# A change to a kernel

A Trainium2 kernel in raw Bass. Each change is traced through the code before it is run; then its result is given, and at the end why.

## The inputs

From the reference program:

~~~python
kernel_name = 'mk_early_fusion_d1_tok_img256_r4_9b449a'
~~~

The reference program's inputs, by name, type and shape:

~~~text
x: float32 [128, 64, 64, 1]
txt: float32 [128, 32, 64]
L0_tok_p_w: float32 [3, 32]
L0_tok_p_b: float32 [32]
L0_tok_fw1: float32 [4, 32, 32, 12, 12, 2]
L0_tok_fw2: float32 [4, 32, 32, 12, 12, 2]
L0_tok_w_w: float32 [4, 32, 32]
L0_tok_w_b: float32 [4, 32]
L0_tok_bn_g: float32 [4, 32]
L0_tok_bn_b: float32 [4, 32]
L0_tok_q_w: float32 [32, 1]
L0_tok_q_b: float32 [1]
L0_attn_E: float32 [64, 256]
L0_attn_Dx: float32 [256, 64]
L0_attn_Dy: float32 [256, 64]
L0_ffn_Wr: float32 [64, 8]
L0_ffn_W1s: float32 [64, 256]
L0_ffn_b1s: float32 [256]
L0_ffn_W2s: float32 [256, 64]
L0_ffn_b2s: float32 [64]
L0_ffn_W1p: float32 [8, 64, 256]
L0_ffn_b1p: float32 [8, 256]
L0_ffn_W2p: float32 [8, 256, 64]
L0_ffn_b2p: float32 [8, 64]
~~~

## The kernel

This version passes the check below. Parts that the changes do not touch are left out, as marked.

~~~python
from contextlib import ExitStack
import numpy as np
import concourse.bass as bass
from concourse import mybir
F32 = mybir.dt.float32
ALU = mybir.AluOpType
ACT = mybir.ActivationFunctionType
AX = mybir.AxisListType
P = 128
S = 64
C = 32
G = P // C
PX = S * S
M1 = M2 = 12
# ... lines 15 to 19 left out
NB = 18
NP = 8
# ... lines 22 to 24 left out
ACC = DCZ + 2
def shape_constants():
# ... lines 27 to 48 left out
    for g in range(G):
        for s in range(2):
            for a2 in range(2):
                for r in range(4):
                    for b in range(4):
                        p, x = 32 * g + 16 * a2 + 4 * r + b, 16 * r + 4 * (2 * s + a2) + b
                        c, sn = np.cos(ang * x * kx), np.sin(ang * x * kx)
                        for k in range(2):
                            cols, part = slice(16 * k, 16 * k + M1), slice(M1 * k, M1 * k + M1)
                            im = slice(32 + 16 * k, 32 + 16 * k + M1)
# ... lines 59 to 71 left out
    last_px = np.zeros((G, C, 8, 32))
    for g in range(G):
        for m in range(8):
            last_px[g, :, m, 4 * m + g] = 1.0
    last_sp = np.kron(np.eye(G, C), np.ones((C, 1)))
    lin = np.linspace(0.0, 1.0, S, dtype=np.float32)
    planes = np.stack([np.broadcast_to(lin[:, None], (S, S)), np.broadcast_to(lin[None], (S, S)), np.ones((S, S))])
    px = planes.reshape(3, 4, 4, 4, S).transpose(0, 2, 1, 3, 4).reshape(3, PX)
    ft = np.fft.fft2(planes.astype(f))[:, kx.astype(int)][..., :M2]
    ft = np.stack([ft.real, ft.imag], 0).reshape(2, 3, 2, M1, 2, 6).transpose(2, 0, 1, 4, 3, 5)
# ... lines 82 to 102 left out
def walk(eng, n, body, head=2):
# ... lines 104 to 118 left out
class Semaphores:
    def __init__(self, ctx, nc):
        def sem(name):
            return ctx.enter_context(nc.semaphore(name))
# ... lines 123 to 140 left out
        self.sp_ready = sem("sp_ready")
# ... lines 142 to 154 left out
        self.t_ready = sem("t_ready")
# ... lines 156 to 163 left out
        self.aggr = sem("aggr")
        self.pe_step = sem("pe_step")
# ... lines 166 to 175 left out
        self.ev_v = sem("ev_v")
# ... lines 177 to 180 left out
        self.wall_in = sem("wall_in")
        self.gw_done = sem("gw_done")
        self.gw_ready = sem("gw_ready")
# ... lines 184 to 189 left out
        self.lx_ready_v = sem("lx_ready_v")
# ... lines 191 to 195 left out
        self.mixw_in = sem("mixw_in")
        self.ms_done = sem("ms_done")
        self.sx_done = sem("sx_done")
        self.n_step = sem("n_step")
# ... lines 200 to 206 left out
        self.lx_ready = sem("lx_ready")
# ... lines 208 to 216 left out
    def __init__(self, eng, sem, base=0):
        self.eng, self.sem, self.base, self.n = eng, sem, base, 0
# ... lines 219 to 222 left out
def transform_y(nc, K, ps, vt):
    for t in range(2):
        for a in range(4):
            for g in range(G):
# ... lines 227 to 230 left out
def transform_x(nc, K, ps, at):
    for s in range(2):
        for t in range(2):
            for j in range(2):
                for g in range(G):
# ... lines 236 to 240 left out
def turn_pixels(nc, vt, px, half, pair):
    def cols(t):
        return t[:, 2 * pair:2 * pair + 2, CH * half:CH * half + CH]
    return nc.vector.transpose(cols(vt), cols(px.rearrange("p (g m) -> p g m", g=G)))
def turn_rows(nc, at, ps, s):
    return nc.vector.transpose(at[:, s], ps[:, 2 * s:2 * s + 2].rearrange("p a (x c) -> p c a x", c=C))
def turn_modes(nc, sp, ps):
    return nc.vector.transpose(sp[:, :, :, :], ps[:, :, 0:6 * C].rearrange("p g (c k) -> p g k c", k=6))
PIECES = 16
def turn_weights(eng, done, K, piece, earlier=None):
    w, tmp, base = K["mixw"], K["mixtmp"], 3 * (piece if earlier is None else earlier)
    k, t = piece // PIECES, piece % PIECES
    rows = slice(64 * k + C, 64 * k + 2 * C)
    size = C * MODES // PIECES
# ... lines 255 to 262 left out
def load_weights(eng, done, K, fw, layer, block):
    k = block // 2
    src = fw[k][layer].rearrange("i o x y r -> i (o x y) r")
    eng.dma_start(K["mixw"][C * block:C * block + C], src).then_inc(done, 16)
# ... lines 267 to 269 left out
def image_phase(nc, sems, K, images, isp, fw, d):
    s = sems
    size, folds = C * MODES // PIECES, 2 * C * MODES // CH
    with ExitStack() as ctx:
        px = ctx.enter_context(nc.sbuf_tensor("im_u", [P, PX], F32))
        vt = ctx.enter_context(nc.sbuf_tensor("im_vt", [P, G, 1024], F32))
        at = ctx.enter_context(nc.sbuf_tensor("im_at", [P, 2, C, 32], F32))
        sp = ctx.enter_context(nc.sbuf_tensor("im_sp", [P, G, 6, 32], F32))
        spx = ctx.enter_context(nc.sbuf_tensor("im_spx", [P, G, KX, 6], F32))
        flat = K["xm"][:, 0:PX]
        mid = K["xm"][:, PX:3 * PX].rearrange("p (q m) -> p q m", q=2)
        ps = ctx.enter_context(nc.psum_tensor("im_ps", [P, 2, 4, CH], F32))
        gram, wflat = K["gram"], K["mixw"][:, :, :].rearrange("p m r -> p (m r)")
        block = ctx.enter_context(nc.Block())
        def load_image(eng, a, done):
            img = images.rearrange("(g c) (r a b) y -> a c g r (b y)", g=G, r=4, a=4)
            for g in range(G):
                eng.dma_start(px[C * a:C * a + C, 1024 * g:1024 * g + 1024].rearrange("p (r m) -> p r m", r=4), img[a][:, g]).then_inc(done, 16)
        def store_spectra(eng, j, done):
            for k in range(2):
                for ri in range(2):
                    rows = slice(64 * j + C * ri, 64 * j + C * ri + C)
                    eng.dma_start(isp[k, ri, j].rearrange("(g c) m -> c g m", g=G),
                                  spx[rows, :, M1 * k:M1 * k + M1].rearrange("p g x k -> p g (x k)")).then_inc(done, 16)
        @block.sync
        def _(eng):
            load_image(eng, 0, s.u_in0)
            load_image(eng, 1, s.u_in0)
            load_weights(eng, s.w_in, K, fw, 0, 1)
            load_weights(eng, s.w_tmp, K, fw, 0, 3)
            load_weights(eng, s.next_in, K, fw, 0, 0)
            load_weights(eng, s.next_in, K, fw, 0, 2)
            eng.dma_start(flat, images.rearrange("b x y -> b (x y)")).then_inc(s.in_a, 16)
            eng.dma_start(mid, d["grid_mid"].rearrange("(o q) m -> o q m", o=1).broadcast_to([P, 2, PX])).then_inc(s.in_b, 16)
            eng.wait_ge(s.sp_ready, 3)
# ... lines 305 to 308 left out
        def _(pool):
            pool.wait_ge(s.w_tmp, 16)
            for piece in range(PIECES):
                turn_weights(pool, s.mix_high, K, PIECES + piece, piece)
        @block.scalar
        def _(act):
# ... lines 315 to 321 left out
            with nc.allow_non_contiguous_dma("lifting weights, 128 words a piece"):
# ... lines 323 to 327 left out
            act.wait_ge(s.sp_ready, 3)
# ... lines 329 to 334 left out
            for n in range(folds):
                act.wait_ge(s.pw_done, n + 1)
                nc.scalar.copy(wflat[:, CH * n:CH * n + CH], ps[:, 0, n % 4, :]).then_inc(s.pw_ready, 1)
            act.wait_ge(s.sp_out1, 64)
        @block.vector
        def _(dve):
            def pieces(first, last):
                for piece in range(first, last):
                    turn_weights(dve, s.w_fix, K, piece)
            for t in ("lift_mix", "lift_px", "wbd"):
                nc.vector.memset(K[t][:], 0.0).then_inc(s.yo_zero, 1)
            nc.vector.memset(K["xm"][:, 2 * HALF * K["images"]:], 0.0).then_inc(s.aggr, 1)
            nc.vector.memset(K["one"][:, :], 1.0).then_inc(s.aggr, 1)
# ... lines 348 to 358 left out
            turn_modes(nc, sp, ps[:, 1]).then_inc(s.sp_ready, 1)
            dve.wait_ge(s.sp_ready, 1)
            for k in range(2):
                nc.vector.tensor_copy(spx[:, :, M1 * k:M1 * k + M1, :],
                                      sp[:, :, :, 16 * k:16 * k + M1].rearrange("p g k x -> p g x k")).then_inc(s.sp_ready, 1)
            pieces(6, PIECES)
# ... lines 365 to 388 left out
def spectra(K):
    B = K["images"]
    return K["xm"][:, 0:2 * HALF * B].rearrange("p (k h x b) -> p k h x b", k=6, h=2, x=M1)
def mix_buffers(K, ps, scratch):
    def bank_pairs(t):
        return t.rearrange("p (n k) c -> p n k c", n=2)
    return {"yb": bank_pairs(ps[:, 0]), "zb": bank_pairs(ps[:, 1]), "junk": scratch[:, 0:4 * CH].rearrange("p (q c) -> p q c", q=4),
            "zc": scratch[0:C, 4 * CH:4 * CH + P],
            "wv": K["mixw"][:, :, :].rearrange("p (o x y) r -> p x y r o", o=C, x=M1)}
# ... lines 398 to 400 left out
def mix_parameters(eng, s, K, par, layer):
    for g in range(G):
        rows = slice(C * g, C * g + C)
        for name in ("w_b", "bn_g", "bn_b"):
            eng.dma_start(K[name][rows, :], par[name][layer].rearrange("(c o) -> c o", o=1)).then_inc(s.par_in, 16)
def channel_weights(eng, s, K, par, layer, slot, done):
    for g in range(G):
        rows = slice(C * g, C * g + C)
        eng.dma_start(K["wbd"][rows, slot, rows], par["w_w"][layer]).then_inc(done, 16)
def dense_weights(eng, s, K, par, layer):
    for q in range(4):
        src = par["w_w"][layer].rearrange("c (o d) -> c o d", o=1).broadcast_to([C, G, C])
        eng.dma_start(K["wall"][C * q:C * q + C, :].rearrange("p (o d) -> p o d", o=G), src).then_inc(s.wall_in, 16)
def mix_scalar(nc, act, s, K, M, first, raw):
    if first:
        view, PB = spectra(K), K["images"] // NP
        act.wait_ge(s.const_in, 128 * 2)
        for p in range(NP):
            act.wait_ge((s.in_a, s.in_b)[p % 2], 64 * (p // 2 + 1))
            nc.scalar.copy(view[:, :, 1, :, PB * p:PB * p + PB], raw[:, p % 2, 1].rearrange("p b (x k) -> p k x b", k=6)).then_inc(s.xm_a, 1)
    act.wait_ge(s.s_ready, 1)
    acc, junk, yb = K["acc"], M["junk"], M["yb"]
    for n in range(NB):
        nb = n % 2
        act.wait_ge(s.mix_done, n + 1)
        nc.scalar.copy(unit(K, n, 0), yb[:, nb, 0]).then_inc(s.ev_a, 1)
# ... lines 427 to 430 left out
        nc.scalar.activation(junk[:, 0, lo:CH], yb[:, nb, 0, lo:CH], ACT.Square,
                             accum_out=acc[:, Y2 + 2 * n:Y2 + 2 * n + 1]).then_inc(s.ms_done, 1)
        if n == 0:
            nc.scalar.activation(junk[64:P, 0, 0:P], yb[64:P, 0, 0, 0:P], ACT.Square,
                                 accum_out=acc[64:P, Y2 + 2 * NB:Y2 + 2 * NB + 1]).then_inc(s.st_done, 1)
        at_least(act, s.ms_done, 2 * n)
        act.wait_ge(s.ev_v, n + 1)
        nc.scalar.activation(junk[:, 1, :], unit(K, n, 1), ACT.Square,
                             accum_out=acc[:, Y2 + 2 * n + 1:Y2 + 2 * n + 2]).then_inc(s.ms_done, 1)
def mix_vector(nc, dve, s, K, M, first, raw):
    ve = nc.vector
    B = K["images"]
    acc, dc, junk, zc, yb, zb, view = K["acc"], K["dc"], M["junk"], M["zc"], M["yb"], M["zb"], spectra(K)
    ve.memset(acc[:, :], 0.0).then_inc(s.s_ready, 1)
    if first:
        PB = B // NP
# ... lines 447 to 449 left out
        ve.tensor_copy(K["pwbd"][:, :], zb[:, 0, 1, 0:P]).then_inc(s.pw_ready, 1)
        dve.wait_ge(s.pw_done, 2)
        ve.tensor_copy(K["pst"][:, :], zb[:, 1, 1, 0:4]).then_inc(s.pw_ready, 1)
        dve.wait_ge(s.const_in, 128 * 2)
# ... lines 454 to 462 stand in the diff
                                       1.0, 0.0, ALU.mult, ALU.add, acc[rows, at:at + 1])
    for n in range(NB):
        nb = n % 2
        dve.wait_ge(s.mix_done, n + 1)
        ve.tensor_copy(unit(K, n, 1), yb[:, nb, 1]).then_inc(s.ev_v, 1)
# ... lines 468 to 471 left out
        product(n, 0, slice(P if n == 0 else 0, CH), slice(0, P), YZ + 2 * n).then_inc(s.zt_done, 1)
        if n == 0:
            product(n, 0, slice(0, P), slice(64, P), YZ + 2 * NB).then_inc(s.step, 1)
            ve.tensor_copy(zc[:, :], zb[0:C, 0, 0, 0:P]).then_inc(s.step, 1)
            dve.wait_ge(s.step, 2)
            ve.tensor_tensor_reduce(dc[:, :], zc[:, :], zc[:, :], 1.0, 0.0, ALU.mult, ALU.add,
                                    acc[0:C, DCZ + first:DCZ + first + 1]).then_inc(s.step, 1)
            dve.wait_ge(s.step, 3)
            ve.tensor_tensor(dc[:, :], zc[:, :], unit(K, 0, 0)[0:C, 0:P], ALU.add).then_inc(s.step, 1)
        dve.wait_ge(s.ev_v, n + 1)
# ... lines 482 to 484 left out
        product(n, 1, slice(0, CH), slice(0, P), YZ + 2 * n + 1).then_inc(s.zt_done, 1)
        if n == 4:
            dve.wait_ge(s.zt_done, 10)
            for x in range(1, M1):
# ... lines 489 to 491 left out
                ve.tensor_tensor_reduce(junk[0:64, 3, at:at + B], view[0:64, 0, 0, x], view[0:64, 0, 1, M1 - x], 1.0, 0.0,
                                        ALU.mult, ALU.add, acc[0:64, PAIR + x - 1:PAIR + x]).then_inc(s.step, 1)
def mix_tensor(nc, pe, s, K, M, first):
    yb, zb, wv, view = M["yb"], M["zb"], M["wv"], spectra(K)
    if first:
        pe.wait_ge(s.w_in, 64)
        nc.tensor.matmul(zb[:, 0, 1, 0:P], K["lift_px"][:, :], K["wbd"][:, 0, :], start=True, stop=True).then_inc(s.pw_done, 1)
        nc.tensor.matmul(zb[:, 1, 1, 0:4], K["wbd"][:, 0, :], K["lift_st"][:, :], start=True, stop=True).then_inc(s.pw_done, 1)
        pe.wait_ge(s.pw_ready, 2)
# ... lines 501 to 515 stand in the diff
        for j in range(2):
            for r in range(2):
                for k in range(2):
                    rows = slice(64 * k + C * r, 64 * k + C * r + C)
                    at = 64 * j + C * r
                    ins = nc.tensor.matmul(zb[at:at + C, nb, k, :], zw[rows, rows], unit(K, n, j)[rows], start=True, stop=True)
# ... lines 522 to 526 left out
        for x4 in range(4):
            x = 4 * xq + x4
            for j in range(2):
                for r in range(2):
                    for k in range(2):
                        rows = slice(64 * k, 64 * k + 64)
                        at = 64 * j + C * r
# ... lines 534 to 540 stand in the diff
    c = Chain(dve, s.n_step)
    c.then(ve.tensor_tensor(w[:, :], K["acc"][:, :], K["wtab"][:, :], ALU.mult))
    c.then(ve.tensor_reduce(t[:, 0:1], w[:, :], AX.X, ALU.add))
    c.then(ve.bn_stats(st[:, 0:6], K["dc"][:, :]))
    c.then(ve.bn_aggr(st[:, 6:8], st[:, 0:6]))
    if first:
        gram, pst = K["gram"], K["pst"]
        c.then(ve.memset(ones[:, :], 1.0))
        c.then(ve.tensor_tensor(t[:, 1:2], gram[:, 3:4], gram[:, 3:4], ALU.mult))
# ... lines 550 to 555 stand in the diff
    if first:
        c.then(ve.tensor_tensor(t[:, 9:10], pst[:, 0:1], t[:, 5:6], ALU.mult))
        for q in range(2):
            c.then(ve.tensor_tensor(t[:, 10:11], pst[:, 1 + q:2 + q], t[:, 6 + q:7 + q], ALU.mult))
            c.then(ve.scalar_tensor_tensor(out=t[:, 9:10], in0=t[:, 10:11], scalar=2.0, in1=t[:, 9:10],
                                           op0=ALU.mult, op1=ALU.add))
        c.then(ve.tensor_tensor(t[:, 9:10], t[:, 9:10], pst[:, 0:1], ALU.mult))
        c.then(ve.tensor_tensor(t[:, 2:3], t[:, 2:3], t[:, 9:10], ALU.add))
        for q in range(2):
            c.then(ve.tensor_tensor(t[:, 10:11], pst[:, 1 + q:2 + q], pst[:, 1 + q:2 + q], ALU.mult))
            c.then(ve.tensor_scalar(t[:, 10:11], t[:, 10:11], float(B), None, ALU.mult))
            c.then(ve.tensor_tensor(t[:, 10:11], t[:, 10:11], K["grid_sq"][:, 0:1], ALU.mult))
            c.then(ve.tensor_tensor(t[:, 2:3], t[:, 2:3], t[:, 10:11], ALU.add))
    c.then(ve.tensor_scalar(t[:, 8:9], t[:, 2:3], inv, EPS, ALU.mult, ALU.add))
    c.then(ve.tensor_scalar(t[:, 9:10], t[:, 4:5], 1.0 / PX / PX, None, ALU.mult))
    c.then(ve.tensor_tensor(t[:, 8:9], t[:, 8:9], t[:, 9:10], ALU.add))
    dve.sem_inc(s.aggr, 1)
    dve.wait_ge(s.act_step, 1)
    c.then(ve.reciprocal(t[:, 12:13], t[:, 11:12]))
    c.then(ve.tensor_tensor(scale, t[:, 12:13], K["bn_g"][:, 0:1], ALU.mult))
    c.then(ve.scalar_tensor_tensor(out=t[:, 13:14], in0=t[:, 3:4], scalar=1.0 / PX, in1=K["w_b"][:, 0:1],
                                   op0=ALU.mult, op1=ALU.add))
    c.then(ve.tensor_tensor(t[:, 13:14], K["w_b"][:, 0:1], t[:, 13:14], ALU.subtract))
    c.then(ve.tensor_tensor(t[:, 13:14], t[:, 13:14], scale, ALU.mult))
    c.then(ve.tensor_tensor(bias, K["bn_b"][:, 0:1], t[:, 13:14], ALU.add))
    dve.sem_inc(s.aggr, 1)
def norm_tensor(nc, pe, s, K, first, t, st, ones, ps):
    pe.wait_ge(s.aggr, 1)
    if first:
        nc.tensor.matmul(ps[:, 3:6], ones[:, :], K["gram"][:, 0:3], start=True, stop=True)
    else:
        pe.wait_ge(s.gw_ready, 1)
        nc.tensor.matmul(ps[:, 0:1], K["gw"][:, :], K["one"][:, :], start=True, stop=False)
    nc.tensor.matmul(ps[:, 0:1], K["groupsum"][:, :], t[:, 0:1], start=first, stop=True)
    nc.tensor.matmul(ps[:, 1:3], K["groupsum"][0:C, :], st[:, 6:8], start=True, stop=True).then_inc(s.pe_step, 1)
def inverse_x(nc, K, ps, yt, s):
    for t in range(2):
        for j in range(2):
            for g in range(G):
# ... lines 595 to 598 left out
def turn_inverse(nc, st, ps, s):
    return nc.vector.transpose(st[:, s].rearrange("p h c x -> p c h x"),
                               ps[:, 2 * s:2 * s + 2, :].rearrange("p j (m c) -> p c j m", c=C))
def inverse_y(nc, K, ps, st, half):
    for d in range(2):
        for b in range(4):
            for a1 in range(2):
                for g in range(G):
                    rows, col = slice(C * g, C * g + C), 256 * d + S * b
                    lines = st[rows, half, 8 * d + 2 * b:8 * d + 2 * b + 2, :, a1].rearrange("p x c -> p (x c)")
# ... lines 609 to 616 left out
def modes_window(K, i):
    B = K["images"]
    flat = K["xm"][:, G * i:G * i + 1]
    return bass.AP(flat.tensor, flat.offset, [list(flat.ap[0]), [KX * B, 6], [1, G], [B, 32]])
def turn_spectrum(nc, K, yt, i):
    return nc.vector.transpose(yt[:, :, :, :], modes_window(K, i))
def layer_phase(nc, sems, tag, K, V, n, images, isp, par, fw, layer, scale_bias, grid_ft):
    s = sems
    first = images is not None
    scale, bias = scale_bias
    with ExitStack() as ctx:
        v = ctx.enter_context(nc.sbuf_tensor(f"p_v{tag}", [P, 3, PX], F32))
        vt = ctx.enter_context(nc.sbuf_tensor(f"p_vt{tag}", [P, G, 1024], F32))
        at = ctx.enter_context(nc.sbuf_tensor(f"p_at{tag}", [P, 2, C, 32], F32))
        sp = ctx.enter_context(nc.sbuf_tensor(f"p_sp{tag}", [P, G, 6, 32], F32))
        st = ctx.enter_context(nc.sbuf_tensor(f"p_t{tag}", [P, 2, 16, C, 2], F32))
        yt = ctx.enter_context(nc.sbuf_tensor(f"p_yt{tag}", [P, 6, G, C], F32))
        ps = ctx.enter_context(nc.psum_tensor(f"p_ps{tag}", [P, 2, 4, CH], F32))
        n_w = ctx.enter_context(nc.sbuf_tensor(f"n_w{tag}", [P, ACC], F32))
# ... lines 636 to 641 stand in the diff
        M = mix_buffers(K, ps, vt[:, :, :].rearrange("p g m -> p (g m)"))
        raw, PB = None, K["images"] // NP
        if first:
            raw = v[:, 1:3].rearrange("p q m -> p (q m)")[:, 0:4 * PB * HALF].rearrange("p (q j b m) -> p q j b m", q=2, j=2, m=HALF)
        def store_half(eng, i, half):
            b = i % 2
            for a in range(4):
# ... lines 649 to 654 stand in the diff
            def load(i, half):
                at_least(eng, s.um_done, 2 * i - 1 + half if i else 0)
                if first:
                    img = images.rearrange("(n g) (r a b) y -> n g a r (b y)", g=G, r=4, a=4)[i]
# ... lines 659 to 663 left out
            if first:
                channel_weights(eng, s, K, par, layer, 0, s.w_in)
# ... lines 666 to 682 left out
                mix_parameters(eng, s, K, par, layer)
                for half in range(2):
                    for g in range(G):
# ... lines 686 to 691 left out
            else:
                dense_weights(eng, s, K, par, layer)
                for half in range(2):
                    load(0, half)
                mix_parameters(eng, s, K, par, layer)
                channel_weights(eng, s, K, par, layer, 0, s.w_in)
            eng.wait_ge(s.zed_done, NB)
# ... lines 699 to 706 stand in the diff
            eng.wait_ge(s.next_in, 64)
            for b in range(4):
# ... lines 709 to 715 stand in the diff
                        nc.gpsimd.tensor_copy(view[64 * k:64 * k + 64, :, j, :, G * i:G * i + G],
# ... lines 717 to 726 stand in the diff
            def evict(i, e, half):
                field = v[:, 1 + i % 2].rearrange("p (g m) -> p g m", g=G)
                if i >= 2:
                    act.wait_ge(u_out[2 * (i % 2) + half], 64 * (i // 2))
# ... lines 731 to 735 left out
            mix_scalar(nc, act, s, K, M, first, raw)
            act.wait_ge(s.aggr, 2)
            nc.scalar.activation(n_t[:, 11:12], n_t[:, 8:9], ACT.Sqrt).then_inc(s.act_step, 1)
            act.wait_ge(s.aggr, 3)
            for i in range(n):
                evict(i, 0, 0)
                evict(i, 1, 1)
# ... lines 743 to 748 stand in the diff
            def spectrum_turn(i):
                at_least(dve, s.ix_done, 2 * i)
                turn_spectrum(nc, K, yt, i).then_inc(s.yt_ready, 1)
            def inverse_turn(i):
                for half in range(2):
                    dve.wait_ge(s.ix_done, 2 * i + half + 1)
                    if i >= 1:
                        dve.wait_ge(s.um_done, 2 * (i - 1) + half + 1)
                    turn_inverse(nc, st, ps[:, 1], half).then_inc(s.t_ready, 1)
# ... lines 758 to 767 left out
            def modes_turn(i):
                dve.wait_ge(s.fx_done, i + 1)
                at_least(dve, s.sx_done, 4 * i)
                turn_modes(nc, sp, ps[:, 0]).then_inc(s.sp_ready, 1)
            def gram_sum(i):
                moments, total = ps[:, 1, 0, 0:C], K["gacc"][:, :]
                dve.wait_ge(s.gm_done, i + 1)
                dve.wait_ge(s.gm_ready, i + 1)
                ve.tensor_tensor(total, total, moments, ALU.add).then_inc(s.gm_ready, 1)
            mix_vector(nc, dve, s, K, M, first, raw)
# ... lines 778 to 799 stand in the diff
                    pixels_turn(i, 0, 1)
                    pixels_turn(i, 1, 0)
                    pixels_turn(i, 1, 1)
                if i + 2 < n:
# ... lines 804 to 807 left out
        def _(pe):
            depth, weights = (4, K["pwbd"][:, :]) if first else (C, K["wbd"][:, 0, :])
            def pixels(i, half):
                e = half
                pe.wait_ge(u_in[half], 16 * loads * i + 16 * (loads + before))
                if half == 0:
                    at_least(pe, s.sp_ready, i)
                else:
                    pe.wait_ge(s.t_ready, 2 * i + 2)
                    at_least(pe, s.gm_ready, i)
                pe.nop(nofuse=True)
                for a in range(4):
                    for g in range(G):
# ... lines 821 to 823 left out
                if half == 0:
                    pe.wait_ge(s.t_ready, 2 * i + 1)
                    pe.nop(nofuse=True)
                inverse_y(nc, K, ps[:, e], st, half).then_inc(s.um_done, 1)
# ... lines 828 to 835 left out
            def y_product(i, more):
                pe.wait_ge(s.vt_ready, 4 * i + 4)
                if more:
                    pe.wait_ge(s.uo_ready, 4 * i + 6)
                else:
                    pe.wait_ge(s.sp_ready, i + 1)
                pe.nop(nofuse=True)
                transform_y(nc, K, ps[:, 0], vt).then_inc(s.fy_done, 1)
            def moments(i, more):
                if more:
                    pe.wait_ge(s.uo_ready, 4 * i + 7)
                else:
                    pe.wait_ge(s.gm_ready, i + 1)
                pe.nop(nofuse=True)
                gram_product(nc, ps[:, 1, 0, 0:C], vt).then_inc(s.gm_done, 1)
            def x_product(i):
# ... lines 852 to 860 stand in the diff
            pe.wait_ge(s.zt_done, 2 * NB)
            spectrum(0)
# ... lines 863 to 878 stand in the diff
    NV = 9
    scale, bias = scale_bias
    with ExitStack() as ctx:
        def sb(name, shape):
            return ctx.enter_context(nc.sbuf_tensor("l_" + name, shape, F32))
        n_w, n_t, n_s, n_1 = sb("nw", [P, ACC]), sb("nt", [P, 16]), sb("ns", [C, 8]), sb("n1", [P, 1])
        w_sp, qs = sb("wsp", [P, C]), sb("qs", [P, 4])
        own, scratch = sb("v", [P, 4, PX]), sb("j", [P, 4 * CH + P])
        ps = ctx.enter_context(nc.psum_tensor("l_ps", [P, 8, CH], F32))
        M = mix_buffers(K, ps[:, :, :].rearrange("p (e b) c -> p e b c", e=2), scratch)
# ... lines 889 to 898 left out
        def lines(k):
            x = 4 * (k % 3)
            return pj.rearrange("p (x h b) -> p x h b", x=M1, h=3)[:, x:x + 4, k // 3]
        block = ctx.enter_context(nc.Block())
        @block.gpsimd
        def _(pool):
            nc.gpsimd.memset(L["ones"][:, :], 1.0).then_inc(s.yo_zero, 1)
        @block.sync
        def _(eng):
            def load(k):
                eng.dma_start(v[k % NV], V[order[k]]).then_inc(arrived(k)[0], 16)
            dense_weights(eng, s, K, par, layer)
            for k in range(4):
                load(k)
            mix_parameters(eng, s, K, par, layer)
# ... lines 914 to 918 left out
            with nc.allow_non_contiguous_dma("the last channel weights, turned"):
                for g in range(G):
                    eng.dma_start(L["wt"][:, g, :], d["w_w"][layer].rearrange("c o -> o c")).then_inc(s.const_in, 16)
# ... lines 922 to 935 left out
        def _(act):
            mix_scalar(nc, act, s, K, M, False, None)
            act.wait_ge(s.aggr, 2)
            nc.scalar.activation(n_t[:, 11:12], n_t[:, 8:9], ACT.Sqrt).then_inc(s.act_step, 1)
            for k in range(0, 9, 2):
                act.wait_ge(s.pj_done, k + 1)
                nc.scalar.copy(lines(k), ps[:, k % 7, :].rearrange("p (x b) -> p x b", b=B)).then_inc(s.pj_ready, 1)
            act.wait_ge(s.pj_ready, 5)
            act.wait_ge(s.pj_ready_v, 4)
            for t in range(4):
                cols = slice(3 * B * (t % 2), 3 * B * (t % 2) + 3 * B)
                act.dma_start(project[t // 2][:, :, cols], pj[C * t:C * t + 4, :].rearrange("p (x m) -> p x m", x=M1)).then_inc(s.pj_out, 16)
            act.wait_ge(s.pj_out, 64)
            src = project.rearrange("k (j r) x m -> k j r x m", j=2)
            for j in range(2):
                for r in range(2):
                    for k in range(2):
                        at = 64 * j + KX * r + M1 * k
                        act.dma_start(sj[at:at + M1, :], src[k, j, r]).then_inc(s.pj_in, 16)
            for half in range(2):
                act.wait_ge(s.lx_done, half + 1)
                nc.scalar.copy(tx[:, 3 * B * half:3 * B * half + 3 * B], ps[:, half, 0:3 * B]).then_inc(s.lx_ready, 1)
            act.wait_ge(s.lx_ready, 2)
            act.wait_ge(s.lx_ready_v, 2)
# ... lines 960 to 966 left out
            for k in range(0, 8, 2):
                act.wait_ge(s.sum_done, k + 1)
                nc.scalar.activation(hb[:, CH * k:CH * k + CH], ps[:, k, :], ACT.Identity, bias=qs[:, 3:4]).then_inc(s.hq_ready, 1)
        @block.vector
# ... lines 971 to 976 stand in the diff
            norm_vector(nc, dve, s, K, B, False, scale_bias, n_w, n_t, n_s, n_1, ps[:, 0, :])
            dve.wait_ge(s.const_in, 16 * 13)
            ve.tensor_tensor(qs[:, 0:1], scale, L["q4"][:, :], ALU.mult).then_inc(s.wq_ready, 1)
            ve.tensor_tensor(qs[:, 1:2], bias, L["q4"][:, :], ALU.mult).then_inc(s.wq_ready, 1)
# ... lines 981 to 991 left out
            for half in range(2):
                dve.wait_ge(s.lx_done, half + 1)
                ve.tensor_copy(tx[:, 3 * B * (2 + half):3 * B * (3 + half)], ps[:, 2 + half, 0:3 * B]).then_inc(s.lx_ready_v, 1)
# ... lines 995 to 999 left out
        def _(pe):
            mix_tensor(nc, pe, s, K, M, False)
            norm_tensor(nc, pe, s, K, False, n_t, n_s, n_1, ps[:, 0, :])
# ... lines 1003 to 1006 left out
            nc.tensor.matmul(ps[:, 7, 1:2], L["ones"][:, :], qs[0:C, 1:2], start=True, stop=True).then_inc(s.wq_done, 1)
# ... lines 1008 to 1050 left out
            pe.wait_ge(s.lx_ready, 2)
            pe.wait_ge(s.lx_ready_v, 2)
# ... lines 1053 to 1059 left out
def operator(nc, ctx, sems, d, h_img):
    B = d["x"].shape[0]
    n = B // G
    layers = d["w_w"].shape[0]
    def sb(name, shape, c=ctx):
        return c.enter_context(nc.sbuf_tensor("k_" + name, shape, F32))
    K = {
        "mixw": sb("mixw", [P, C * MODES, 2]), "mixtmp": sb("mixtmp", [P, C * MODES // PIECES]), "xm": sb("xm", [P, (2 * HALF + 8) * B]), "images": B,
# ... lines 1068 to 1070 left out
        "gacc": sb("gacc", [P, C]), "wall": sb("wall", [P, P]), "gw": sb("gw", [C, P]), "one": sb("one", [C, 1]),
# ... lines 1072 to 1074 left out
        K[name] = sb(name, list(d[name].shape))
    K["grid_px"] = d["grid_px"]
    sb_t = sb("scale_bias", [P, 2])
    scale_bias = (sb_t[:, 0:1], sb_t[:, 1:2])
    V = nc.dram_tensor("field", (n, P, PX), F32).ap()
    isp = nc.dram_tensor("image_spectrum", (2, 2, 2, B, HALF), F32).ap()
    project = nc.dram_tensor("projected_spectrum", (2, 4, M1, 6 * B), F32).ap()
# ... lines 1082 to 1085 left out
    fw = (d["fw1"], d["fw2"])
    for name, shape in (("lift_mix", [P, P]), ("lift_px", [P, P]), ("lift_st", [P, 4])):
        K[name] = sb(name, shape)
    image_phase(nc, s, K, images, isp, fw, d)
    end_phase(nc, s)
    layer_phase(nc, s, "_0", K, V, n, images, isp, par, fw, 0, scale_bias, d["grid_ft"])
    end_phase(nc, s)
    with nc.Fori(1, layers - 1) as layer:
        layer_phase(nc, s, "", K, V, n, None, None, par, fw, layer, scale_bias, None)
        end_phase(nc, s)
    with ExitStack() as c:
        L = {"q4": sb("q4", [P, 1], c), "qb": sb("qb", [P, 1], c), "ones": sb("ones", [C, P], c), "wt": sb("wt", [C, G, C], c)}
        for name in ("last_x", "last_y", "last_px", "last_sp"):
            L[name] = sb(name, list(d[name].shape), c)
        last_phase(nc, s, K, L, V, n, par, layers - 1, scale_bias, d, h_img, project, spread)
# ... lines 1101 to 1106 left out
def norm_statistics(nc, chain, st, w):
    ve = nc.vector
    me, se, mo, so = (st[:, :, j] for j in (1, 2, 4, 5))
# ... lines 1110 to 1113 left out
    chain.then(ve.scalar_tensor_tensor(out=w[:, 1], in0=w[:, 1], scalar=0.25, in1=w[:, 1], op0=ALU.mult, op1=ALU.mult))
# ... lines 1115 to 1118 left out
def token_norm_phase(nc, sems, W, h_img, txt, d, le_dram):
    s = sems
    h = W["e"]
    T, B, D = h.shape
    halves = (slice(0, B // 2), slice(B // 2, B))
    with ExitStack() as ctx:
# ... lines 1125 to 1129 left out
        ps = ctx.enter_context(nc.psum_tensor("t_ps", [P, 6, P], F32))
        block = ctx.enter_context(nc.Block())
        @block.sync
        def _(eng):
# ... lines 1134 to 1142 left out
            for g, half in enumerate(halves):
                eng.wait_ge(s.aggr, 7 + g)
# ... lines 1145 to 1157 left out
        def _(act):
            for g, half in enumerate(halves):
                act.wait_ge(s.aggr, 1 + g)
                nc.scalar.activation(le[:, half], h[:, half], ACT.Square).then_inc(s.act_step, 1)
            for g, half in enumerate(halves):
                act.wait_ge(s.aggr, 3 + g)
                nc.scalar.activation(w[:, 4, half], w[:, 3, half], ACT.Sqrt).then_inc(s.act_step, 1)
            for g, half in enumerate(halves):
                act.wait_ge(s.aggr, 5 + g)
                nc.scalar.activation(w[:, 5, half], w[:, 2, half], ACT.Sqrt).then_inc(s.act_step, 1)
        @block.vector
        def _(dve):
            ve = nc.vector
            c = Chain(dve, s.step)
            c.then(ve.memset(W["ones"][:, :], 1.0))
# ... lines 1173 to 1176 left out
            for half, done in zip(halves, (s.in_a, s.in_b)):
# ... lines 1178 to 1181 left out
                dve.sem_inc(s.aggr, 1)
            for g, half in enumerate(halves):
# ... lines 1184 to 1186 left out
                dve.sem_inc(s.aggr, 1)
            for g, half in enumerate(halves):
# ... lines 1189 to 1195 left out
                dve.sem_inc(s.aggr, 1)
                c.then(ve.tensor_tensor(h[:, half], h[:, half], spread_over(w1, D), ALU.mult))
            for g, half in enumerate(halves):
# ... lines 1199 to 1201 left out
                dve.sem_inc(s.aggr, 1)
def expert_weights(nc, eng, X, d, done):
    D = d["Wr"].shape[0]
    E = X["w1"].shape[1] - 1
# ... lines 1206 to 1217 left out
def update_phase(nc, sems, W, X, d, usum):
    s = sems
    T, B, D = W["e"].shape
    n, CT = B // 8, 4 * T
    with ExitStack() as ctx:
# ... lines 1223 to 1233 left out
        def _(pe):
# ... lines 1235 to 1253 left out
            def sums(i):
                pe.wait_ge(s.u_in0, 2 * i + 2)
                pe.wait_ge(s.u_in1, 2 * i + 2)
                at_least(pe, s.sp_ready, i // 2 - 1)
                pe.nop(nofuse=True)
                for q in range(2):
                    for h in range(2):
                        at = 32 * (2 * (i % 2) + h)
                        ins = nc.tensor.matmul(image_pairs(pr[at:at + 32, i // 2 % 2, 0:CT]), W["ones"][:, :], tokens_of(i, h, q),
# ... lines 1263 to 1279 left out
        def _(dve):
# ... lines 1281 to 1285 left out
            def sums_out(j):
                dve.wait_ge(s.fx_done, 2 * j + 2)
                ve.tensor_copy(row[:, j, :], pr[:, j % 2, 0:CT]).then_inc(s.sp_ready, 1)
# ... lines 1289 to 1299 left out
        def _(eng):
            loaded = expert_weights(nc, eng, X, d, s.w_in)
            eng.wait_ge(s.sp_ready, n // 2)
# ... lines 1303 to 1309 left out
def decay_phase(nc, sems, usum, coef):
    s = sems
    B, T = usum.shape
    with ExitStack() as ctx:
# ... lines 1314 to 1319 left out
        def _(eng):
            eng.dma_start(us[:, :], usum).then_inc(s.in_a, 16)
            eng.wait_ge(s.aggr, 1)
# ... lines 1323 to 1325 left out
        def _(dve):
# ... lines 1327 to 1342 left out
            dve.sem_inc(s.aggr, 1)
# ... lines 1344 to 1352 left out
def attention_phase(nc, sems, W, h_img, txt, coef, le_dram, e2t_dram):
    s = sems
    T, B, D = W["e"].shape
    NB = 8
    n, HT, CT = B // NB, 4 * T, NB * T
    READ, VALUE, ROW = (slice(NB * j, NB * j + NB) for j in range(3))
    NORM = 8
    with ExitStack() as ctx:
        def sb(name, shape):
            return ctx.enter_context(nc.sbuf_tensor("at_" + name, shape, F32))
# ... lines 1363 to 1373 left out
        st = sb("st", [T, 3 * NB, 6])
# ... lines 1375 to 1435 left out
        def _(act):
            def body(k, par, r):
                act.wait_ge(s.aggr, k + 1)
                nc.scalar.activation(w[:, par, 4], w[:, par, 3], ACT.Sqrt).then_inc(s.act_step, 1)
                if valid(k):
                    at_least(act, s.mix_done, 4 * k)
                    for q in range(2):
                        act.wait_ge(s.t2_done, 2 * k + q + 1)
                        nc.scalar.copy(lat[:, HT * q:HT * q + HT], ps_t[q][0:D, 0:HT]).then_inc(s.a2_ready, 1)
                j = k - 2
                if valid(j):
                    act.wait_ge(s.hq_ready, j + 1)
                    nc.scalar.copy(W["h2"][:, bass.ds(NB * j, NB), :], hb[:, par]).then_inc(s.uo_ready, 1)
                    at_least(act, e_out[par], 16 * (r - 1))
                    for q in range(2):
                        act.wait_ge(s.tt_done, 2 * j + q + 1)
                        nc.scalar.copy(e2t[:, par, HT * q:HT * q + HT], ps_t[q][0:D, 0:HT]).then_inc(s.t_ready, 1)
                    act.wait_ge(s.t_ready, 2 * j + 2)
                    act.dma_start(e2t_dram[:, bass.ds(CT * j, CT)], e2t[:, par, :]).then_inc(e_out[par], 16)
                    act.wait_ge(s.um_done, j + 1)
                    nc.scalar.copy(W["gate"][:, bass.ds(NB * j, NB), :], logits.rearrange("p (b e) -> p b e", b=NB))\
                        .then_inc(s.sp_ready, 1)
# ... lines 1458 to 1461 left out
        def _(dve):
            ve = nc.vector
            def stats(src, cols):
                for b in range(NB):
                    ve.bn_stats(st[:, cols.start + b, :], src[:, b, :]).then_inc(s.st_done, 1)
# ... lines 1467 to 1494 left out
            def body(k, par, r):
# ... lines 1496 to 1508 left out
                dve.sem_inc(s.aggr, 1)
# ... lines 1510 to 1526 left out
            ve.memset(st[:, :, :], 0.0).then_inc(s.w_fix, 1)
# ... lines 1528 to 1533 left out
        def _(pe):
# ... lines 1535 to 1557 left out
            def body(k, par, r):
# ... lines 1559 to 1595 left out
                if valid(j):
                    pe.wait_ge(s.t_ready, 2 * j + 2)
# ... lines 1598 to 1604 left out
def gate_phase(nc, sems, W, d, gates):
    s = sems
    T, B, D = W["e"].shape
    E = 8
    with ExitStack() as ctx:
        def sb(name, shape):
            return ctx.enter_context(nc.sbuf_tensor("g_" + name, shape, F32))
        p, q, first, tmp = (sb(x, [T, B, E]) for x in ("p", "q", "first", "tmp"))
# ... lines 1613 to 1641 left out
        def _(act):
            act.wait_ge(s.aggr, 1)
# ... lines 1644 to 1646 left out
        def _(pe):
            pe.wait_ge(s.w_in, 256)
            pe.wait_ge(s.aggr, 2)
# ... lines 1650 to 1660 left out
        def _(dve):
# ... lines 1662 to 1668 left out
            dve.sem_inc(s.aggr, 1)
# ... lines 1670 to 1688 left out
            dve.sem_inc(s.aggr, 1)
# ... lines 1690 to 1702 left out
def expert_phase(nc, sems, W, X, out, e2t_dram, gates):
    s = sems
    T, B, D = W["e"].shape
    E, NB = 8, 4
    n, CT = B // NB, NB * T
    TILES = 2 * (E + 1)
    with ExitStack() as ctx:
        def sb(name, shape, dt=F32):
            return ctx.enter_context(nc.sbuf_tensor("x_" + name, shape, dt))
# ... lines 1712 to 1754 left out
        def _(dve):
# ... lines 1756 to 1769 left out
            def body(i, par, r, last):
                dve.wait_ge(m_in[par], 16 * r + 16)
                later = not (isinstance(i, int) and i == 0)
                for j in range(2, TILES):
                    dve.wait_ge(s.a_ready, TILES * i + j + 1)
                    h = ht[:, j % 6, :]
                    ve.tensor_tensor(h, h, mask[:, par, j // 2 - 1, :], ALU.mult).then_inc(s.t_ready, 1)
# ... lines 1777 to 1785 left out
        def _(pe):
# ... lines 1787 to 1800 left out
            def outputs(i, par, e):
# ... lines 1802 to 1804 left out
                else:
                    pe.wait_ge(s.t_ready, 2 * E * i + 2 * e)
# ... lines 1807 to 1835 left out
def tokens(nc, ctx, sems, d, h_img, out):
    B, L, D = d["txt"].shape
    T = S + L
    def sb(name, shape, c=ctx):
        return c.enter_context(nc.sbuf_tensor("w_" + name, shape, F32))
# ... lines 1841 to 1847 left out
    E, F = d["W1p"].shape[0], d["W1p"].shape[2]
# ... lines 1849 to 1873 left out
    B = d["x"].shape[0]
# ... lines 1875 to 1889 left out
    B, L, D = inputs["txt"].shape
# ... lines 1891 to 1900 left out
~~~

## The check

Each version is built for the chip and then run in the instruction-level simulator with its race detector on. The run must end, and the outputs must be finite and agree with the reference within bounds. A version can fail by a data race, a semaphore race, a deadlock, NaN or inf, wrong values, a read of memory that it has not written, or a refusal by the build. The simulator fills memory that was never written with NaN and refuses most reads of bytes that still belong to an earlier tile.

## Change 1, to the kernel above

~~~diff
--- before.py
+++ after.py
@@ -454,9 +454,6 @@
         for p in range(NP):
             dve.wait_ge((s.in_a, s.in_b)[p % 2], 64 * (p // 2 + 1))
             ve.tensor_copy(view[:, :, 0, :, PB * p:PB * p + PB], raw[:, p % 2, 0].rearrange("p b (x k) -> p k x b", k=6)).then_inc(s.xm_v, 1)
-    else:
-        dve.wait_ge(s.gw_done, 1)
-        ve.tensor_tensor(K["gw"][:, :], zb[0:C, 1, 1, 0:P], K["wall"][0:C, :], ALU.mult).then_inc(s.gw_ready, 1)
     dve.wait_ge(s.s_ready, 1)
     def product(n, k, cols, rows, at):
         return ve.tensor_tensor_reduce(junk[rows, 2 + k, cols], zb[rows, n % 2, k, cols], unit(K, n, k)[rows, cols],
@@ -501,15 +498,10 @@
         pe.wait_ge(s.xm_v, NP)
         pe.wait_ge(s.xm_a, NP)
         pe.nop(nofuse=True)
-    else:
-        pe.wait_ge(s.wall_in, 64)
-        nc.tensor.matmul(zb[0:C, 1, 1, 0:P], K["gacc"][:, :], K["wall"][:, :], start=True, stop=True).then_inc(s.gw_done, 1)
     zw = K["pwbd"][:, :] if first else K["wbd"][:, 1, :]
     for n in range(NB):
         k6, xq, nb = n // 3, n % 3, n % 2
         at_least(pe, s.zt_done, 2 * (n - 1))
-        if n == 1 and not first:
-            pe.wait_ge(s.gw_ready, 1)
         if n == 2:
             pe.wait_ge(s.step, 4)
         pe.nop(nofuse=True)
@@ -534,7 +526,14 @@
                         ins = nc.tensor.matmul(yb[at:at + C, nb, k, P * x4:P * x4 + P], wv[rows, x, 6 * j + k6, r],
                                                view[rows, k6, j, x, :], start=True, stop=True)
         ins.then_inc(s.mix_done, 1)
-def norm_vector(nc, dve, s, K, B, first, scale_bias, w, t, st, ones, ps):
+    if not first:
+        pe.wait_ge(s.wall_in, 64)
+        pe.wait_ge(s.ev_v, NB - 1)
+        nc.tensor.matmul(yb[0:C, 0, 1, 0:P], K["gacc"][:, :], K["wall"][:, :], start=True, stop=True).then_inc(s.gw_done, 1)
+def gram_weights(nc, dve, s, K, product):
+    dve.wait_ge(s.gw_done, 1)
+    nc.vector.tensor_tensor(K["gw"][:, :], product, K["wall"][0:C, :], ALU.mult).then_inc(s.gw_ready, 1)
+def norm_vector(nc, dve, s, K, B, first, scale_bias, w, t, st, ones, ps, between=None):
     ve = nc.vector
     scale, bias = scale_bias
     inv = 1.0 / (B * PX)
@@ -550,6 +549,8 @@
         c.then(ve.scalar_tensor_tensor(out=gram[:, 0:1], in0=t[:, 1:2], scalar=-1.0 / PX, in1=gram[:, 0:1],
                                        op0=ALU.mult, op1=ALU.add))
     dve.sem_inc(s.aggr, 1)
+    if between is not None:
+        between()
     dve.wait_ge(s.pe_step, 1)
     width = 6 if first else 3
     c.then(ve.tensor_copy(t[:, 2:2 + width], ps[:, 0:width]))
@@ -636,6 +637,7 @@
         n_t = ctx.enter_context(nc.sbuf_tensor(f"n_t{tag}", [P, 16], F32))
         n_s = ctx.enter_context(nc.sbuf_tensor(f"n_s{tag}", [C, 8], F32))
         n_1 = ctx.enter_context(nc.sbuf_tensor(f"n_1{tag}", [P, P if first else 1], F32))
+        LATER = 6
         u_in, u_out = [s.u_in0, s.u_in1], [s.u_out0, s.u_out1, s.u_out2, s.u_in2]
         loads, before = (2, 4) if first else (1, 0)
         view = spectra(K)
@@ -649,6 +651,9 @@
                 rows, cols = slice(C * a, C * a + C), slice(CH * half, CH * half + CH)
                 field = V[i].rearrange("(g c) (h a m) -> a h c g m", g=G, a=4, h=2)[a, half]
                 eng.dma_start(field, v[rows, 1 + b].rearrange("p (g m) -> p g m", g=G)[:, :, cols]).then_inc(u_out[2 * b + half], 16)
+        def last_modes(j, k):
+            return (view[64 * k:64 * k + 64, :, j, :, G * (n - 1):G * n],
+                    sp[64 * j:64 * j + 64, :, :, 16 * k:16 * k + M1].rearrange("p g k x -> p k x g"))
         block = ctx.enter_context(nc.Block())
         @block.sync
         def _(eng):
@@ -699,8 +704,8 @@
             channel_weights(eng, s, K, par, layer + 1, 1, s.next_in)
             eng.wait_ge(s.mix_done, NB)
             for i in range(n):
-                if i < 4:
-                    load_weights(eng, s.mixw_in, K, fw, layer + 1, i)
+                if LATER <= i < LATER + 4:
+                    load_weights(eng, s.mixw_in, K, fw, layer + 1, i - LATER)
                 if i + 1 < n:
                     load(i + 1, 0)
                     load(i + 1, 1)
@@ -709,7 +714,7 @@
                 eng.wait_ge(u_out[b], 64 * len(range(b // 2, n, 2)))
         @block.gpsimd
         def _(pool):
-            for i in range(n):
+            for i in range(n - 1):
                 pool.wait_ge(s.sp_ready, i + 2)
                 for j in range(2):
                     for k in range(2):
@@ -717,10 +722,10 @@
                                               sp[64 * j:64 * j + 64, :, :, 16 * k:16 * k + M1].rearrange("p g k x -> p k x g"))\
                             .then_inc(s.sx_done, 1)
                 pool.wait_ge(s.sx_done, 4 * i + 4)
-                if i == 3:
+                if i == LATER + 3:
                     pool.wait_ge(s.mixw_in, 64)
-                if 3 <= i < 3 + PIECES:
-                    for piece in range(2 * (i - 3), 2 * (i - 3) + 2):
+                if LATER + 3 <= i < LATER + 3 + PIECES:
+                    for piece in range(2 * (i - LATER - 3), 2 * (i - LATER - 3) + 2):
                         turn_weights(pool, s.w_fix, K, piece)
         @block.scalar
         def _(act):
@@ -743,6 +748,9 @@
                 act.wait_ge(s.uo_ready, 4 * i + 4)
                 store_half(act, i, 0)
                 store_half(act, i, 1)
+            act.wait_ge(s.sp_ready, n + 1)
+            for k in range(2):
+                nc.scalar.copy(*last_modes(1, k)).then_inc(s.lx_ready, 1)
         @block.vector
         def _(dve):
             ve = nc.vector
@@ -778,22 +786,29 @@
             dve.wait_ge(s.ev_a, NB)
             dve.wait_ge(s.ev_v, NB)
             spectrum_turn(0)
+            if not first:
+                gram_weights(nc, dve, s, K, M["yb"][0:C, 0, 1, 0:P])
             dve.wait_ge(s.zt_done, 2 * NB)
             dve.wait_ge(s.ms_done, 2 * NB)
             dve.wait_ge(s.par_in, 16 * 12)
-            norm_vector(nc, dve, s, K, G * n, first, scale_bias, n_w, n_t, n_s, n_1, ps[:, 0, 0])
+            norm_vector(nc, dve, s, K, G * n, first, scale_bias, n_w, n_t, n_s, n_1, ps[:, 0, 0], lambda: inverse_turn(0))
             ve.memset(K["gacc"][:, :], 0.0).then_inc(s.gm_ready, 1)
             dve.sem_inc(s.sp_ready, 1)
-            inverse_turn(0)
             spectrum_turn(1)
             for i in range(n + 1):
                 if i >= 1:
                     rows_turn(i - 1)
-                    gram_sum(i - 1)
+                    if i < n:
+                        gram_sum(i - 1)
                 if i < n:
                     pixels_turn(i, 0, 0)
                 if i >= 1:
                     modes_turn(i - 1)
+                if i == n:
+                    dve.wait_ge(s.sp_ready, n + 1)
+                    for k in range(2):
+                        ve.tensor_copy(*last_modes(0, k)).then_inc(s.lx_ready_v, 1)
+                    gram_sum(n - 1)
                 if i + 1 < n:
                     inverse_turn(i + 1)
                 if i < n:
@@ -852,9 +867,9 @@
                 pe.wait_ge(s.a2_ready, 2 * i + 2)
                 pe.nop(nofuse=True)
                 transform_x(nc, K, ps[:, 0], at).then_inc(s.fx_done, 1)
-            def forward(i, more):
-                y_product(i, more)
-                moments(i, more)
+            def forward(i):
+                y_product(i, True)
+                moments(i, True)
                 x_product(i)
             mix_tensor(nc, pe, s, K, M, first)
             pe.wait_ge(s.ms_done, 2 * NB)
@@ -863,16 +878,18 @@
             norm_tensor(nc, pe, s, K, first, n_t, n_s, n_1, ps[:, 0, 0])
             if not first:
                 pe.wait_ge(s.w_in, 64)
-            pe.wait_ge(s.t_ready, 1)
+            pe.wait_ge(s.aggr, 2)
             pixels(0, 0)
             pixels(0, 1)
             spectrum(1)
             with pe.Fori(1, n) as i:
                 pixels(i, 0)
                 pixels(i, 1)
-                forward(i - 1, True)
+                forward(i - 1)
                 spectrum(i + 1)
-            forward(n - 1, False)
+            y_product(n - 1, False)
+            x_product(n - 1)
+            moments(n - 1, False)
 def last_phase(nc, sems, K, L, V, n, par, layer, scale_bias, d, h_img, project, spread):
     s = sems
     B = G * n
@@ -971,6 +988,7 @@
         def _(dve):
             ve = nc.vector
             mix_vector(nc, dve, s, K, M, False, None)
+            gram_weights(nc, dve, s, K, M["yb"][0:C, 0, 1, 0:P])
             dve.wait_ge(s.zt_done, 2 * NB)
             dve.wait_ge(s.ms_done, 2 * NB)
             dve.wait_ge(s.par_in, 16 * 12)
~~~

### Trace

1. The diff in order.
 - `mix_vector`: the non-first `gw` product (read of `zb[0:C,1,1]`) leaves.
 - `mix_tensor`: the gacc×wall matmul into `zb[0:C,1,1,0:P]` and the `gw_ready` wait at n==1 leave. After the loop comes a matmul into `yb[0:C,0,1,0:P]` behind `wall_in` 64 and `ev_v` 17.
 - New `gram_weights` on VectorE, called in `layer_phase` and `last_phase`.
 - `norm_vector` gains `between`, used for `inverse_turn(0)`.
 - `LATER = 6` shifts weight loads (sync) and turns (pool).
 - The pool spectrum loop stops at n-2. ScalarE (j=1) and VectorE (j=0) copy the last group, counting `lx_ready` and `lx_ready_v`.
 - `gram_sum(n-1)` moves behind `modes_turn(n-1)`; PE swaps the last `moments` and `x_product`.
 - PE waits `aggr` 2 instead of `t_ready` 1 before `pixels(0, 0)`.

2. Sizes. `yb[..., P*x4:P*x4+P]` receives `view[rows, k6, j, x, :]`, whose last dimension is B, so B = 128 and n = 32. NB = 18.

3. The moved matmul's bank. In `layer_phase`, `yb[:,0,1]` is `ps[:,0,1]`. Units with nb = 0 are n = 0, 2, ..., 16. The reader of `yb[:, nb, 1]` is `ve.tensor_copy(unit(K, n, 1), yb[:, nb, 1]).then_inc(s.ev_v, 1)`. Unit 16 is the 17th increment, and `pe.wait_ge(s.ev_v, NB - 1)` waits for exactly 17. ScalarE's Square of k=1 reads `unit(K, n, 1)` from SBUF, and its k=0 reads are in `ps[:,0,0]`. Unit 17's matmuls and reads are on nb = 1. The bank is free. Lines 427-430 and 468-471 are left out.

4. Does VectorE read it before it is written? `gram_weights` opens with `dve.wait_ge(s.gw_done, 1)`, and the matmul carries that increment. `wall` was loaded before it through `wall_in` 64, so the VectorE read of `wall` follows transitively. `gacc` is zeroed only after `norm_vector`, later on VectorE than the `gw_done` wait.

5. Does PE overwrite `ps[:,0,1]` before VectorE has read it? After `mix_tensor` PE runs `spectrum(0)`, whose output `turn_inverse` reads from `ps[:, 1]`; the visible gate is `zt_done` 36. Then `norm_tensor` waits `gw_ready` 1 before touching `ps[:,0,0]`. `pixels(0, 0)` comes after that. The read is ordered. With the old product gone from `zb[:,1,1]`, the removed n==1 wait has nothing left to protect.

6. In `last_phase`, M is built on `(e b)`, so the product is in bank 1. `norm_tensor` follows `mix_tensor` and waits `aggr` 1 and `gw_ready` 1. VectorE calls `gram_weights` before raising `aggr`. The order holds with no circular wait.

7. `inverse_turn(0)` inside `norm_vector`: can it deadlock? It waits `ix_done` 1 and 2, produced by PE's `spectrum(0)`, which stands before `norm_tensor` and so before PE's `aggr` wait. `spectrum_turn(0)` was issued earlier on VectorE. VectorE has raised `aggr` to 1 before `between()`, and PE can raise `pe_step`. No cycle. It reads `ps[:,1]` while `norm_tensor` writes `ps[:,0,0]`: different banks, so the collision rule of the Trainium skill's PSUM page is not touched.

8. `aggr` 2 in place of `t_ready` 1. The hazard is `pixels(0, 0)` writing `ps[:,0,0]` while VectorE still copies `ps[:, 0:width]`. The copy is a chain step several steps before the second `dve.sem_inc(s.aggr, 1)`, and `t[:, 8:9]` depends on it through the chain. The body of Chain is left out, but passing code already hands `t` and `st` to other engines this way. `pixels(0, 0)` still has `pe.wait_ge(s.t_ready, 2 * i + 1)` before `inverse_y`, and `pixels(0, 1)` waits `t_ready` 2 before overwriting `ps[:,1]`. Both `inverse_turn` reads are covered.

9. Weight shift. Sync loads blocks 0..3 at trips 6, 7, 8, 9, after `mix_done` 18, so no reader of `mixw` remains. Pool waits `mixw_in` 64 at i = 9 and turns pieces 2(i-9), 2(i-9)+1 for 9 ≤ i < 25: pieces 0..31, and the loop reaches 30. Could pool's wait block sync? Sync reaches trip 9 after `load(9, 1)`, which needs `um_done` 18 from pixels of group 8. That needs at most `sx_done` for earlier groups, which pool has given. No cycle.

10. Last spectrum copies, shapes: destination `[64, 6, 12, 4]`, source `p g k x -> p k x g` gives `[64, 6, 12, 4]`. They are SBUF to SBUF, three free dimensions, starts at partitions 0 or 64, one input each, so none of them is the two-input instruction of the quadrant hazard. `mix_scalar` already runs a copy of three free dimensions on this view.

11. Last copies, order. `sp_ready` starts at 1 from `dve.sem_inc`, and `modes_turn(31)` makes it 33 = n+1; both engines wait 33. `modes_turn(31)` needs `sx_done` 124, and pool groups 0..30 give 4·31 = 124. The columns 124..127 were last read by `spectrum_turn(31)`, issued at trip 29. PE's spectrum work consumed its result before `fx_done` 32, which `modes_turn(31)` waits for, so that read is done. ScalarE writes h = 1, VectorE h = 0, pool other columns: disjoint.

12. The tail on PE and VectorE. VectorE at i = 32: `rows_turn(31)`, `modes_turn(31)` waiting `fx_done` 32, the copies, then `gram_sum(31)` waiting `gm_done` 32. PE: `y_product(31)` waits `sp_ready` 32 (from `modes_turn(30)`), `x_product(31)` waits `a2_ready` 64, then `moments(31)` waits `gm_ready` 32, which is 1 plus `gram_sum(0..30)`. `gram_sum(30)` runs at i = 31 under `if i < n`. The swap matches VectorE's new order, and no wait closes a cycle. `ps[:,1,0]` is free at that point because `vt_ready` 128 in `y_product` follows the eviction of the last pixels.

13. End of phase. Nothing printed waits for `lx_ready`, `lx_ready_v` or the last `gm_ready` in this phase, and `last_phase` later waits `lx_ready` 1 and 2. Could a stale count or an unfinished copy leak over? Semaphores such as `gw_done` and `aggr` restart at 1 in every phase, so `end_phase` must reset counts. Its lines are left out, as is how the Block closes its engines. The printed lines show no fault, yet this is the least proved place.

14. Weighing. The riskiest new access is the matmul into `yb[0:C, 0, 1]` among evictions and later pixel writes; it is closed by `pe.wait_ge(s.ev_v, NB - 1)` before and `pe.wait_ge(s.gw_ready, 1)` after. The final copies are closed by `sp_ready` n+1 inside the phase and rest on `end_phase` beyond it. The forecast is a pass, with the remaining doubt on the phase boundary.

Verdict before the run: it passes the check (chance of passing: 80 in 100).

### Result

The version passed the check. It also gave the right result on a Trainium2 chip.

## Why change 1 passed

A near version failed with a data race:

~~~text
PsumBankConflict: PSUM bank conflict (core 0): DVE READ(p_ps_0) and the earlier PE WRITE(p_ps_0) both use PSUM bank 0, partitions 0-31, and nothing orders them: the earlier instruction is PE instruction #840 and engine DVE is only synchronized with PE instructions through #839.
Prior Instruction I-4236 :  PE Matmult out=[dt.float32@p_ps_0_set:[[4096, 32], [1, 512]]] in=[dt.float32@p_v_0_set:[[12288, 4], [1, 512]], dt.float32@k_pwbd_set:[[128, 4], [1, 32]]] start_tensor_calc=True stop_tensor_calc=False tile_size=(32, 32) tile_position=(0, 0) 
[cut]
~~~

From that version to this one:

~~~diff
--- before.py
+++ after.py
@@ -879,5 +879,5 @@
             if not first:
                 pe.wait_ge(s.w_in, 64)
-            pe.wait_ge(s.t_ready, 1)
+            pe.wait_ge(s.aggr, 2)
             pixels(0, 0)
             pixels(0, 1)
~~~

The easiest place to break is PSUM bank `ps[:, 0, 0]`, between normalization and the first pixel product. VectorE reads it in `c.then(ve.tensor_copy(t[:, 2:2 + width], ps[:, 0:width]))`, after `dve.wait_ge(s.pe_step, 1)`. PE overwrites it in `pixels(0, 0)`.

The change runs `inverse_turn(0)` through `between`, before that wait, so `t_ready` can reach 1 before the copy. In the near version `pe.wait_ge(s.t_ready, 1)` therefore no longer orders the copy before the pixels. In the starting kernel it did, because `inverse_turn(0)` stood after the whole of `norm_vector`.

The near version's message fits: PE #840 writes `p_ps_0` with a 4-row `k_pwbd` operand and 512 columns, which is a pixel product. VectorE was synchronized only through #839, likely the matmul that raises `pe_step`. The reader is likely the statistics copy; the message prints no id for it.

`pe.wait_ge(s.aggr, 2)` restores the order: the second `dve.sem_inc(s.aggr, 1)` follows the copy and steps that use its result. That the chain waits at each step rests on the `Chain` body, which is left out. The PSUM page of the Trainium skill gives the rule: two engines must not touch one bank and quadrant at once.

The trace in hindsight. Step 8 decided it: it names the hazard between `pixels(0, 0)` and the copy and closes it with the second `aggr` increment. Step 14 ranks the `yb` matmul above it, though the near version broke at step 8's place.

Step 13 has two false phrases. "waits `lx_ready` 1 and 2": the printed waits are `lx_ready` 2 and `lx_ready_v` 2. "Semaphores such as `gw_done` and `aggr` restart at 1 in every phase": `gw_done` is absent from the first layer phase, where `if not first` skips its matmul.

Steps 3, 8, 11 and 13 rested partly on left-out lines. The passing run settles step 13's doubt about counts and copies crossing the phase end, for the simulator; the chip gave the right result as well.

To carry over. When a reordering moves an instruction earlier on its engine, check each wait on that instruction's semaphore for other work it silently ordered, here a PSUM read by the same engine before PE reuses the bank.
